# Column one-hots of the edge-count phase moved from the Vector engine to the Pool engine, with cell-end waits moved to the Scalar engine

A Trainium2 kernel in raw Bass, reviewed for correctness before it was run.

## The reference

~~~python
import numpy as np
import jax
import jax.numpy as jnp
def _softmax(x, axis=-1):
    return jax.nn.softmax(x, axis=axis)
def _gelu(x):
    return jax.nn.gelu(x, approximate=True)
def _silu(x):
    return jax.nn.silu(x)
def _sigmoid(x):
    return jax.nn.sigmoid(x)
def _layernorm(x, axis=-1, eps=1e-05):
    m = jnp.mean(x, axis=axis, keepdims=True)
    v = jnp.var(x, axis=axis, keepdims=True)
    return (x - m) / jnp.sqrt(v + eps)
def _scatter_add(tgt, idx, src, axis=0):
    return tgt.at[idx].add(src)
def _segment_sum(src, seg, n):
    return jax.ops.segment_sum(src, seg, n)
kernel_name = 'mk_gps_d1_gnn_r8_e2f42a'
def setup_inputs(seed: int=0):
    np.random.seed(seed)
    _w = jnp.asarray
    def _rec_inputs():
        import jax
        import jax.numpy as jnp
        _gk = jax.random.key(seed)
        x = -0.0003713 + 1 * jax.random.normal(jax.random.fold_in(_gk, 1), (6250, 256), jnp.float32)
        src = jax.random.randint(jax.random.fold_in(_gk, 2), (200000,), 0, 6250, jnp.int32)
        dst = jnp.minimum((6250 * jax.random.uniform(jax.random.fold_in(_gk, 3), (200000,)) ** 2.0).astype(jnp.int32), 49999)
        _o = jnp.argsort(dst, stable=True)
        src = src[_o]
        dst = dst[_o]
        return (x, src, dst)
    x, src, dst = _rec_inputs()
    def _L0_gnn_setup():
        import jax, jax.numpy as jnp
        import numpy as np
        N = 6250
        E = 200000
        D = 256
        H = 256
        EPS = 1e-05
        def _gnn_layer(x, row, col, W, b, g, beta):
            n = x.shape[0]
            neigh = x[col]
            agg = jax.ops.segment_sum(neigh, row, num_segments=n)
            deg = jax.ops.segment_sum(jnp.ones((row.shape[0],), x.dtype), row, num_segments=n)
            deg = jnp.maximum(deg, 1.0)[:, None]
            h = (x + agg / deg) @ W.T + b
            mu = jnp.mean(h, axis=-1, keepdims=True)
            var = jnp.mean(jnp.square(h - mu), axis=-1, keepdims=True)
            hn = (h - mu) * jax.lax.rsqrt(var + EPS) * g + beta
            return jax.nn.silu(hn)
        key = jax.random.key(seed)
        ks = jax.random.split(key, 12)
        x = jax.random.normal(ks[0], (N, D), dtype=jnp.float32)
        edge_index = jax.random.randint(ks[1], (2, E), 0, N, dtype=jnp.int32)
        s0 = 1.0 / np.sqrt(D)
        s1 = 1.0 / np.sqrt(H)
        W0 = jax.random.uniform(ks[2], (H, D), jnp.float32, -s0, s0)
        b0 = jax.random.uniform(ks[3], (H,), jnp.float32, -s0, s0)
        g0 = jnp.ones((H,), jnp.float32)
        beta0 = jnp.zeros((H,), jnp.float32)
        W1 = jax.random.uniform(ks[4], (H, H), jnp.float32, -s1, s1)
        b1 = jax.random.uniform(ks[5], (H,), jnp.float32, -s1, s1)
        g1 = jnp.ones((H,), jnp.float32)
        beta1 = jnp.zeros((H,), jnp.float32)
        return {'x': x, 'edge_index': edge_index, 'W0': W0, 'b0': b0, 'g0': g0, 'beta0': beta0, 'W1': W1, 'b1': b1, 'g1': g1, 'beta1': beta1}
    _L0_gnn_all = _L0_gnn_setup()
    _L0_gnn_in = {k: v for k, v in _L0_gnn_all.items() if k in ('W0', 'b0', 'g0', 'beta0', 'W1', 'b1', 'g1', 'beta1')}
    del _L0_gnn_all
    def _L0_mix_setup():
        import jax, jax.numpy as jnp
        import numpy as np
        HEADS, DIM_HEAD = (8, 64)
        EPS = 1e-05
        def instance_norm(t):
            mu = jnp.mean(t, axis=-1, keepdims=True)
            var = jnp.mean((t - mu) ** 2, axis=-1, keepdims=True)
            return (t - mu) * jax.lax.rsqrt(var + EPS)
        key = jax.random.key(seed)
        k1, k2, k3, k4 = jax.random.split(key, 4)
        B, N, D = (8, 1024, 256)
        inner = HEADS * DIM_HEAD
        x = jax.random.normal(k1, (B, N, D), jnp.float32)
        w_qkv = jax.random.normal(k2, (3 * inner, D), jnp.float32) / np.sqrt(D).astype(np.float32)
        w_out = jax.random.normal(k3, (D, inner), jnp.float32) / np.sqrt(inner).astype(np.float32)
        b_out = 0.01 * jax.random.normal(k4, (D,), jnp.float32)
        return {'x': x, 'w_qkv': w_qkv, 'w_out': w_out, 'b_out': b_out}
    _L0_mix_all = _L0_mix_setup()
    _L0_mix_in = {k: v for k, v in _L0_mix_all.items() if k in ('w_qkv', 'w_out', 'b_out')}
    del _L0_mix_all
    def _L0_ffn_setup():
        import math
        import jax, jax.numpy as jnp
        import numpy as np
        CAPACITY_FACTOR = 1.25
        TOP_K = 2
        LN_EPS = 1e-05
        def _layer_norm(x, gamma, beta):
            mu = jnp.mean(x, axis=-1, keepdims=True)
            var = jnp.var(x, axis=-1, keepdims=True)
            return (x - mu) * jax.lax.rsqrt(var + LN_EPS) * gamma + beta
        key = jax.random.key(seed)
        ks = jax.random.split(key, 4)
        B, S, D, F, E = (8, 512, 256, 512, 8)
        x = jax.random.normal(ks[0], (B, S, D), dtype=jnp.float32)
        Wr = jax.random.normal(ks[1], (D, E), dtype=jnp.float32) / np.sqrt(D)
        br = jnp.zeros((E,), jnp.float32)
        W1 = jax.random.normal(ks[2], (E, D, F), dtype=jnp.float32) / np.sqrt(D)
        b1 = jnp.zeros((E, F), jnp.float32)
        W2 = jax.random.normal(ks[3], (E, F, D), dtype=jnp.float32) / np.sqrt(F)
        b2 = jnp.zeros((E, D), jnp.float32)
        gamma = jnp.ones((D,), jnp.float32)
        beta = jnp.zeros((D,), jnp.float32)
        return {'x': x, 'Wr': Wr, 'br': br, 'W1': W1, 'b1': b1, 'W2': W2, 'b2': b2, 'gamma': gamma, 'beta': beta}
    _L0_ffn_all = _L0_ffn_setup()
    _L0_ffn_in = {k: v for k, v in _L0_ffn_all.items() if k in ('Wr', 'br', 'W1', 'b1', 'W2', 'b2', 'gamma', 'beta')}
    del _L0_ffn_all
    return {'x': x, 'src': src, 'dst': dst, 'L0_gnn_W0': _L0_gnn_in['W0'], 'L0_gnn_b0': _L0_gnn_in['b0'], 'L0_gnn_g0': _L0_gnn_in['g0'], 'L0_gnn_beta0': _L0_gnn_in['beta0'], 'L0_gnn_W1': _L0_gnn_in['W1'], 'L0_gnn_b1': _L0_gnn_in['b1'], 'L0_gnn_g1': _L0_gnn_in['g1'], 'L0_gnn_beta1': _L0_gnn_in['beta1'], 'L0_mix_w_qkv': _L0_mix_in['w_qkv'], 'L0_mix_w_out': _L0_mix_in['w_out'], 'L0_mix_b_out': _L0_mix_in['b_out'], 'L0_ffn_Wr': _L0_ffn_in['Wr'], 'L0_ffn_br': _L0_ffn_in['br'], 'L0_ffn_W1': _L0_ffn_in['W1'], 'L0_ffn_b1': _L0_ffn_in['b1'], 'L0_ffn_W2': _L0_ffn_in['W2'], 'L0_ffn_b2': _L0_ffn_in['b2'], 'L0_ffn_gamma': _L0_ffn_in['gamma'], 'L0_ffn_beta': _L0_ffn_in['beta']}
def reference(x, src, dst, L0_gnn_W0, L0_gnn_b0, L0_gnn_g0, L0_gnn_beta0, L0_gnn_W1, L0_gnn_b1, L0_gnn_g1, L0_gnn_beta1, L0_mix_w_qkv, L0_mix_w_out, L0_mix_b_out, L0_ffn_Wr, L0_ffn_br, L0_ffn_W1, L0_ffn_b1, L0_ffn_W2, L0_ffn_b2, L0_ffn_gamma, L0_ffn_beta):
    import jax
    import jax.numpy as jnp
    def _L0_gnn_ref(x, edge_index, W0, b0, g0, beta0, W1, b1, g1, beta1):
        import jax, jax.numpy as jnp
        import numpy as np
        N = 6250
        E = 200000
        D = 256
        H = 256
        EPS = 1e-05
        def _gnn_layer(x, row, col, W, b, g, beta):
            n = x.shape[0]
            neigh = x[col]
            agg = jax.ops.segment_sum(neigh, row, num_segments=n)
            deg = jax.ops.segment_sum(jnp.ones((row.shape[0],), x.dtype), row, num_segments=n)
            deg = jnp.maximum(deg, 1.0)[:, None]
            h = (x + agg / deg) @ W.T + b
            mu = jnp.mean(h, axis=-1, keepdims=True)
            var = jnp.mean(jnp.square(h - mu), axis=-1, keepdims=True)
            hn = (h - mu) * jax.lax.rsqrt(var + EPS) * g + beta
            return jax.nn.silu(hn)
        row, col = (edge_index[0], edge_index[1])
        x = _gnn_layer(x, row, col, W0, b0, g0, beta0)
        x = _gnn_layer(x, row, col, W1, b1, g1, beta1)
        return x
    def _L0_mix_ref(x, w_qkv, w_out, b_out):
        import jax, jax.numpy as jnp
        import numpy as np
        HEADS, DIM_HEAD = (8, 64)
        EPS = 1e-05
        def instance_norm(t):
            mu = jnp.mean(t, axis=-1, keepdims=True)
            var = jnp.mean((t - mu) ** 2, axis=-1, keepdims=True)
            return (t - mu) * jax.lax.rsqrt(var + EPS)
        B, N, _ = x.shape
        H, Dh = (HEADS, DIM_HEAD)
        qkv = jnp.einsum('bnd,ed->bne', x, w_qkv)
        q, k, v = jnp.split(qkv, 3, axis=-1)
        def to_heads(t):
            return t.reshape(B, N, H, Dh).transpose(0, 2, 1, 3)
        q, k, v = (to_heads(q), to_heads(k), to_heads(v))
        k = instance_norm(k)
        v = instance_norm(v)
        dots = jnp.einsum('bhnd,bhne->bhde', k, v)
        out = jnp.einsum('bhnd,bhde->bhne', q, dots) / N
        out = out.transpose(0, 2, 1, 3).reshape(B, N, H * Dh)
        return jnp.einsum('bne,de->bnd', out, w_out) + b_out
    def _L0_ffn_ref(x, Wr, br, W1, b1, W2, b2, gamma, beta):
        import math
        import jax, jax.numpy as jnp
        import numpy as np
        CAPACITY_FACTOR = 1.25
        TOP_K = 2
        LN_EPS = 1e-05
        def _layer_norm(x, gamma, beta):
            mu = jnp.mean(x, axis=-1, keepdims=True)
            var = jnp.var(x, axis=-1, keepdims=True)
            return (x - mu) * jax.lax.rsqrt(var + LN_EPS) * gamma + beta
        B, S, D = x.shape
        E = Wr.shape[1]
        N = B * S
        K = TOP_K
        logits = jnp.mean(x, axis=1) @ Wr + br
        routing_weights = jax.nn.softmax(logits, axis=-1)
        capacity = float(math.ceil(N * CAPACITY_FACTOR / E))
        expected_loads = routing_weights.sum(axis=0) * (N / B)
        scale = jnp.where(expected_loads > capacity, capacity / expected_loads, 1.0)
        routing_weights = jax.nn.softmax(routing_weights * scale, axis=-1)
        rw_tok = jnp.broadcast_to(routing_weights[:, None, :], (B, S, E)).reshape(N, E)
        top_w, top_i = jax.lax.top_k(rw_tok, K)
        top_w = jax.nn.softmax(top_w, axis=-1)
        xf = x.reshape(N, D)
        h = jax.nn.gelu(jnp.einsum('nd,edf->enf', xf, W1) + b1[:, None, :], approximate=False)
        y = jnp.einsum('enf,efd->end', h, W2) + b2[:, None, :]
        w_dense = jnp.zeros((N, E), x.dtype).at[jnp.arange(N)[:, None], top_i].add(top_w)
        out = jnp.einsum('ne,end->nd', w_dense, y).reshape(B, S, D)
        out = _layer_norm(out + x, gamma, beta)
        return out
    edge_index = jnp.stack([src, dst])
    xn = _layernorm(x, axis=-1)
    x = x + _L0_gnn_ref(xn, edge_index, L0_gnn_W0, L0_gnn_b0, L0_gnn_g0, L0_gnn_beta0, L0_gnn_W1, L0_gnn_b1, L0_gnn_g1, L0_gnn_beta1) + _L0_mix_ref(xn[None], L0_mix_w_qkv, L0_mix_w_out, L0_mix_b_out)[0]
    x = x + _L0_ffn_ref(_layernorm(x, axis=-1)[None], L0_ffn_Wr, L0_ffn_br, L0_ffn_W1, L0_ffn_b1, L0_ffn_W2, L0_ffn_b2, L0_ffn_gamma, L0_ffn_beta)[0]
    return x
_drawn_inputs = setup_inputs
def setup_inputs(seed=0):
    import zlib
    import numpy as np
    out = dict(_drawn_inputs(seed))
    spreads = {'L0_gnn_g0': (1.0, 0.2),
     'L0_gnn_beta0': (0.0, 0.1),
     'L0_gnn_g1': (1.0, 0.2),
     'L0_gnn_beta1': (0.0, 0.1),
     'L0_ffn_br': (0.0, 0.1),
     'L0_ffn_b1': (0.0, 0.393),
     'L0_ffn_b2': (0.0, 0.271),
     'L0_ffn_gamma': (1.0, 0.2),
     'L0_ffn_beta': (0.0, 0.1)}
    factors = {'L0_mix_b_out': 7.99}
    for name, (base, spread) in spreads.items():
        noise = np.random.default_rng([zlib.crc32(name.encode()), seed]).standard_normal(out[name].shape)
        drawn = base * np.exp(spread * noise) if base else spread * noise
        out[name] = jnp.asarray(drawn.astype(out[name].dtype))
    for name, factor in factors.items():
        out[name] = (out[name] * factor).astype(out[name].dtype)
    return out
~~~

## The kernel before

This version passed the check below.

Parts that the change does not touch are left out, as marked.

~~~python
from contextlib import ExitStack
import concourse.bass as bass
from concourse import mybir
F32 = mybir.dt.float32
F16 = mybir.dt.float16
BF16 = mybir.dt.bfloat16
I32 = mybir.dt.int32
U16 = mybir.dt.uint16
ALU = mybir.AluOpType
ACT = mybir.ActivationFunctionType
AX = mybir.AxisListType
P = 128
N = 6250
E = 200000
D = 256
DC = D // P
NT = 50
LAST = N // P
RB = LAST + 1
EC = 1564
NP = NT // 2
XW = 2 * D + 2
HEADS, DH = 8, 64
PAIRS = HEADS // 2
INNER = HEADS * DH
NE, F = 8, 512
FJ = 2 * F // P
EPS = 1e-5
X_SCALE = 2048.0
CAP = float(-(-N * 5 // (4 * NE)))
LG_W = 11
W = 1 << LG_W
LG_P = 7
LG_I = LG_W + LG_P
MARK = 1 << 30
ROW_SH, COL_SH, CB_SH = 20, 13, 7
GR = 512
NRG = -(-RB * P // GR)
NCB = RB
G = NRG * NCB
CELL_SH, KC_SH = 16, 9
PAD_NODE = NRG * GR
PADKEY = MARK | (G + 1) << CELL_SH
CELLS = RB << ROW_SH
HEAVY = NT - 1
HALF = NT // 2
CH = W // P
NCH = -(-E // P)
CONSTS = 14 + 8
STEPS = -(-(NCH + G - 1) // 4) * 4
NG = STEPS // 4
PB = [0, 128, 512, 1024, 1536, 2048, STEPS]
CW = 7
NBK = 4
RSLOTS = 8
IOTA = 640
assert W * P >= P * EC and RB <= 49 and G + 1 < 1 << 10 and NCB % CW == 0 and G < IOTA
assert NP % 4 == 1 and NP > 9 and RB == NT - 1 and N <= NCB * P and PAD_NODE >= RB * P
ROUNDS = 2 * LG_P
ROW_WINDOWS, FIRST_TICK, WINDOW_TICKS = 12, 18, 4
WINDOWS = [2] * ROW_WINDOWS + [0, 3, 0, 3, 0, 3, 1, 3, 1, 3, 2, 3, 2, 2]
WSTART = [sum(WINDOWS[:w]) for w in range(len(WINDOWS) + 1)]
assert WSTART[-1] == NT and len(WINDOWS) == ROW_WINDOWS + ROUNDS
def window_of(t):
    return next(w for w in range(len(WINDOWS)) if t < WSTART[w + 1])
def loaded(nc, ap, engine, most):
    return nc.values_load_multi_w_load_instructions(
        ap, engines=(engine,), min_val=1, max_val=most,
# ... lines 69 to 71 left out
M_AT, HEAVY_AT, WMAX_AT, SCALES_AT = 2, 22, 48, 132
OUT_AT = {**{140 + 8 * i: i for i in range(10)}, **{260 + 8 * i: 10 + i for i in range(11)},
          **{388 + 8 * i: 21 + i for i in range(4)}}
TABLE_AT = {424 + 5 * i: i for i in range(NP)}
PIECE_AT = {PB[q] // 4 - 31: q for q in range(1, len(PB) - 1)}
assert len(OUT_AT) == len(TABLE_AT) == NP and max(TABLE_AT) + 2 < NG
SPILL_AT = {n + 9: p for n, p in OUT_AT.items()}
XIN_AT = {n + 13: p + 2 for n, p in OUT_AT.items() if p + 2 < NP}
WRITE_AT = {n + 2: p for n, p in TABLE_AT.items()}
WLOAD_AT = {HEAVY_AT + 18: 0, **{WMAX_AT + 10 * k + 2: k + 1 for k in range(4)}}
REST_AT = 200
class Chain:
    def __init__(self, eng, sem):
        self.eng, self.sem, self.n, self.at = eng, sem, 0, 0
    def link(self, ins):
        ins.then_inc(self.sem, 1)
        self.n += 1
        self.eng.wait_ge(self.sem, self.at + self.n)
        if not isinstance(self.at, int):
            self.eng.nop(nofuse=True)
# ... lines 92 to 114 left out
def gps_layer(nc, x, src, dst, w0, b0, g0, be0, w1, b1, g1, be1, wq, wkv, wo, bo,
              wr, br, fw1, fb1, fw2, fb2, ga, be, out):
    ctx = ExitStack()
    with ctx:
        def sb(name, shape, dt=F32):
            return ctx.enter_context(nc.sbuf_tensor(name, shape, dt))
        def sem(name):
            return ctx.enter_context(nc.semaphore(name))
        counts = nc.dram_tensor("counts", [CELLS, 1], F16, kind="Internal").ap()
        spill = nc.dram_tensor("residual", [NT * P, D], F32, kind="Internal").ap()
        table = [nc.dram_tensor(f"table{n}", [NT * P, 2 * D], F16, kind="Internal").ap() for n in range(2)]
        slabs = counts.rearrange("(r w) o -> r (w o)", w=1 << COL_SH)
        rest = nc.dram_tensor("remainders", [RB << 2 * CB_SH, 1], F16, kind="Internal").ap()
        rests = rest.rearrange("(r w) o -> r (w o)", w=P)
        outer = sb("outer", [P, NT * XW // 2])
        xn = sb("xn", [P, NT * D])
        tabs = sb("tabs", [P, NT * XW // 2])
        ringf = sb("ring", [P, NT * P])
        big = sb("big", [P, 4096])
        xT = [sb(f"xT{b}", [P, 2 * D]) for b in range(2)]
        val = sb("val", [P, 4 * D], F16)
        stats = sb("stats", [P, NT * 6])
        mv = sb("mv", [P, NT * 2])
# ... lines 138 to 153 left out
        heavy = sb("heavy", [P, 8])
        hval = sb("heavy_value", [P, 2], F16)
        fsc = sb("product_scales", [P, 16])
        zsc = sb("z_scales", [P, 2])
        xs, res = outer[:, 0:NT * D], tabs[:, 0:NT * D]
        xtab = [b[:, :].bitcast(F16).rearrange("p (t c) -> p t c", c=XW) for b in (tabs, outer)]
        mean_acc = val[:, :].bitcast(F32)[:, 0:2 * D]
        e_src, e_dst = xn[:, 0:EC].bitcast(I32), xn[:, EC:2 * EC].bitcast(I32)
        e_t1, e_t2 = xn[:, 2 * EC:3 * EC].bitcast(I32), xn[:, 3 * EC:4 * EC].bitcast(I32)
        sort = [ringf[:, 0:W], ringf[:, W:2 * W]]
        zero_t = ringf[:, 6144:6208].bitcast(F16)
        chunk1 = ringf[:, 6208:6224]
        shift = ringf[:, 6272:6400]
        sgn = small[:, 302:304]
        iota16 = val[:, 0:IOTA]
        ones16, minus64 = val[:, IOTA:IOTA + 1], val[0:1, 656:784]
        place = val[0:1, 784:792].bitcast(U16)
        iota_c = outer[:, 11520:12032].bitcast(F16).rearrange("p (c k) -> p c k", k=8)
        field_i = [None, ringf[:, 2 * W:3 * W].bitcast(I32), outer[:, 7616:9664].bitcast(I32)]
        fields = outer[:, 0:3456].bitcast(F16).rearrange("p (a k e) -> p a k e", a=3, e=P)
        diff = outer[:, 4352:7616].bitcast(F16).rearrange("p (a k e) -> p a k e", a=3, e=P)
        chunk_end = outer[:, 12032:12049]
        chunk_end_q = outer[:, 12052:12069]
        cell_of = outer[:, 12072:12088]
        past = outer[:, 0:4352].bitcast(F16).rearrange("p (k t) -> p k t", t=512)
        upto = ringf[:, 0:5120].bitcast(F16).rearrange("p (k g) -> p k g", g=IOTA)
        row_v = outer[:, 7616:8640].rearrange("p (b t) -> p b t", b=2)
        col_v = outer[:, 8640:9152].bitcast(F16).rearrange("p (b t) -> p b t", b=2)
        cell1 = outer[0:1, 9664:10176].bitcast(U16).rearrange("p (b t) -> p b t", b=2)
        ends = outer[0:1, 10176:10496].bitcast(U16)
        step_bank = outer[0:1, 12384:12640].bitcast(U16)
        words = outer[0:1, 12640:12704].bitcast(U16).rearrange("p (b t) -> p b t", b=2)
        xin = [outer[:, 10496 + n * 512:10496 + (n + 1) * 512] for n in range(2)]
        hot_c = ringf[:, 0:1024].bitcast(F16).rearrange("p (b c k) -> p b c k", b=2, k=8)
        hot_r = [ringf[:, 1024 + n * 256:1280 + n * 256].bitcast(F16) for n in range(6)]
        hot_r += [outer[:, 9152 + n * 256:9408 + n * 256].bitcast(F16) for n in range(2)]
        held = ringf[:, 2560:6144].bitcast(F16).rearrange("p (b q c r) -> p b q c r", b=2, q=GR // P, r=P)
        hkeys = tabs[:, 0:W]
        h_a, h_b = tabs[:, 2048:4096], tabs[:, 4096:6144]
        eq = tabs[:, 6144:6144 + W // 2 + 1].bitcast(F16)
        quarter = tabs[:, 7200:7200 + W // 2].bitcast(F16)
        last = tabs[:, 8224:8224 + W // 2].bitcast(F16)
        vh = tabs[:, 9248:9248 + W // 2].bitcast(F16)
        r_first, r_eq = tabs[0:1, 10272:10400], tabs[0:1, 10400:10529]
        r_len, r_full, r_end = tabs[0:1, 10529:10657], tabs[0:1, 10657:10785], tabs[0:1, 10785:10914]
        carry = small[:, 300:301]
        hk = heavy[:, 0:1]
        h_cell, h_node, h_tmp, h_part = (heavy[:, n:n + 1].bitcast(I32) for n in (1, 2, 3, 4))
        h_f = small[:, 286:298]
        h_step = small[:, 272:284]
        wkv_s = tabs[:, 2048:4096]
        wq_s = tabs[:, 4096:5120]
        wo_s = tabs[:, 5120:6144]
        kv = [tabs[:, 6144 + n * 1024:6144 + (n + 1) * 1024] for n in range(4)]
        kv_sq = [tabs[:, 0:1024], tabs[:, 1024:2048], ringf[:, 4096:5120], ringf[:, 5120:6144]]
        kv_of = kv[0]
        m_s = tabs[:, 10240:11264]
        dots_s = tabs[:, 11264:11776]
        zeros = tabs[:, 11776:12288]
        fw_all = tabs[:, 2048:6144]
        g_s = big[:, 0:512]
        gw = [big[:, 512:1024], big[:, 1024:1536]]
        gvec = [(big[:, 1536:1792], big[:, 1792:2048]), (big[:, 2048:2304], big[:, 2304:2560])]
        fw1_in, fw2_in = ringf[:, 0:2048], ringf[:, 2048:4096]
        w1p = big[:, 0:2048].bitcast(F16).rearrange("p (h c) -> p h c", h=2)
        w2p = big[:, 2048:4096].bitcast(F16).rearrange("p (h c) -> p h c", h=2)
        xfp = xtab[1]
        hid = [ringf[:, 4096 + n * 512:4096 + (n + 1) * 512] for n in range(2)]
        hp = ringf[:, 0:2048].bitcast(F16).rearrange("p (s h c) -> p s h c", s=4, h=2)
        gab, beb = fvec[:, 0:D], fvec[:, D:2 * D]
        brow = [big[:, 2560:2816], big[:, 2816:3072]]
        b2two = xT[0][:, :]
        gwp = [w.bitcast(F16).rearrange("p (h c) -> p h c", h=2) for w in gw]
        bparts = [brow[l].bitcast(BF16) for l in range(2)]
        borow, b2row = big[0:1, 3072:3328], b2two[:, 0:D]
        stage = [big[:, 3328:3840], big[:, 0:512]]
        xTs = [t[:, :].bitcast(F16).rearrange("p (h c) -> p h c", h=2) for t in xT]
        slab = [ringf[:, n * 1600:(n + 1) * 1600].bitcast(F16).rearrange("p (c r) -> p c r", r=P) for n in range(4)]
        iota_b = small[:, 50:100]
        mean_all, var_all = mv[:, 0:NT], mv[:, NT:2 * NT]
        mean_s, mean_row = ringf[:, 0:D], ringf[0:1, D:2 * D]
        ps = ctx.enter_context(nc.psum_tensor("banks", [P, 4096], F32))
        bank = [ps[:, n * 512:(n + 1) * 512] for n in range(8)]
        def stats_of(n, b, q):
            k = n // 2 * 48 + b * 24
# ... lines 239 to 257 left out
        def both(ap):
            return ap.unsqueeze(1).to_broadcast([P, 2, D])
        def tile(buf, t, n=1):
            return buf[:, bass.ds(t * D, n * D)]
        s_edges, s_w, s_wmix = sem("edges_in"), sem("weights_in"), sem("mix_weights_in")
        s_x = sem("x_in")
        s_const = sem("constants")
        s_pre = sem("pool_steps")
        s_zt, s_zeroed, s_junk, s_padk = sem("zero_tile"), sem("remainders_cleared"), sem("quarters"), sem("pad_keys")
        s_rows, s_turned, s_evict = sem("rows_sorted"), sem("keys_transposed"), sem("keys_copied_by_act")
        s_run, s_runt = sem("run_facts"), sem("run_facts_transposed")
        s_heavy, s_hcell = sem("heavy_cells"), sem("heavy_cells_written")
        s_dec, s_conv = sem("key_fields"), sem("key_fields_as_f16")
        s_first, s_firstp, s_diff = sem("first_steps"), sem("first_steps_shifted"), sem("field_differences")
        s_past, s_piece, s_ready = sem("chunks_past"), sem("piece_product"), sem("piece_ready")
        s_upto, s_uptop, s_ends = sem("cells_reached"), sem("cell_ends_product"), sem("cell_ends")
        s_hot, s_step, s_free = sem("one_hots"), sem("steps_done"), sem("cell_banks_free")
        s_gate, s_done = sem("groups_open"), sem("cells_done")
        s_cell, s_held = sem("cells_copied"), [sem("cells_stored0"), sem("cells_stored1")]
        s_xin, s_spill = [sem("x_pair_in0"), sem("x_pair_in1")], [sem("residual_out0"), sem("residual_out1")]
        s_dve = sem("dve_chain")
        block = ctx.enter_context(nc.Block())
        s_sc = sem("table_scales")
        s_sq1, s_rs1, s_nmr, s_nrm = sem("ln1_var"), sem("ln1_std"), sem("ln1_scale"), sem("ln1_done")
        s_hi = sem("table1_high")
        s_lo = [sem("table0_low"), sem("table1_low")]
        s_tab = [sem("table0_written"), sem("table1_written")]
        s_hrow = [sem("heavy_rows0"), sem("heavy_rows1")]
        s_wc = sem("kv_weights_centred")
        s_mtp, s_mxT, s_kvp, s_kvc, s_kvq, s_kvr, s_kvs, s_kn, s_dots = (
            sem("mix_transposed"), sem("mix_xT"), sem("kv_product"), sem("kv_copied"), sem("kv_squares"),
            sem("kv_var"), sem("kv_std"), sem("k_scaled"), sem("dots_added"))
        s_dd, s_mp, s_mc, s_gp, s_gc = (sem("dots_diag"), sem("m_product"), sem("m_copied"),
# ... lines 291 to 320 left out
        FN_GROUPS = LAST // 4
# ... lines 322 to 331 left out
        def _(sp):
# ... lines 333 to 341 left out
            for l, (w, g, b, r) in enumerate(((w0, g0, be0, b0), (w1, g1, be1, b1))):
                sp.dma_start(gw[l].rearrange("p (c e) -> p c e", c=DC), w.rearrange("(c p) e -> p c e", p=P)).then_inc(s_w, 16)
                sp.dma_start(gvec[l][0], g.to_broadcast([P, D])).then_inc(s_w, 16)
                sp.dma_start(gvec[l][1], b.to_broadcast([P, D])).then_inc(s_w, 16)
                sp.dma_start(brow[l], r.to_broadcast([P, D])).then_inc(s_w, 16)
            sp.dma_start(borow, bo).then_inc(s_w, 16)
            sp.dma_start(wr_s[:, :].rearrange("p (c e) -> p c e", c=DC), wr.rearrange("(c p) e -> p c e", p=P)).then_inc(s_w, 16)
            sp.dma_start(br_s[:, :], br).then_inc(s_w, 16)
            sp.wait_ge(s_zt, 1)
            sp.dma_start(rests.rearrange("(b p) c -> p b c", p=P), zero_t.unsqueeze(1).to_broadcast([P, RB, P])).then_inc(s_zeroed, 16)
            def x_pair(p):
                sp.dma_start(two(xin[p % 2]), x[p * 2 * P:(p + 1) * 2 * P, :].rearrange("(t p) d -> p t d", p=P)).then_inc(s_xin[p % 2], 16)
            sp.wait_ge(s_conv, 3)
            x_pair(0)
            x_pair(1)
            sp.dma_start(gab, ga.to_broadcast([P, D])).then_inc(s_fvec, 16)
            sp.dma_start(beb, be.to_broadcast([P, D])).then_inc(s_fvec, 16)
            def weights_in(n):
                if n == 0:
# ... lines 361 to 377 left out
            def write_table(l, p):
                sp.wait_ge(s_lo[l], p + 1)
                sp.dma_start(table[l][bass.ds(p * 2 * P, 2 * P), :].rearrange("(t p) c -> p t c", p=P),
                             xtab[l][:, bass.ds(p * 2, 2), 0:2 * D]).then_inc(s_tab[l], 16)
            q = -1
            for n in range(NG):
# ... lines 384 to 393 left out
                if n * 4 == PB[q + 1]:
                    q += 1
                    sp.wait_ge(s_ready, q + 1)
                u = n * 4 + 3 - PB[q]
                cell, = loaded(nc, cell1[:, q % 2, u:u + 1], mybir.EngineType.SP, G + 1)
# ... lines 399 to 420 left out
            sp.wait_ge(s_hcell, 16)
            sp.wait_ge(s_step, STEPS)
            for p in range(3):
                load_slabs(0, p)
# ... lines 425 to 438 left out
            for k, v in enumerate(chosen):
                sp.dma_start(fw1_in[:, k * 1024:(k + 1) * 1024].rearrange("p (c f) -> p c f", c=DC),
                             fw1[bass.ds(v, 1), :, :].rearrange("o (c p) f -> p (o c) f", p=P)).then_inc(s_fw1, 16)
                sp.dma_start(small[:, 80 + 4 * k:84 + 4 * k], fb1[bass.ds(v, 1), :, :].rearrange("o p c -> p (o c)")).then_inc(s_fw1, 16)
            for k, v in enumerate(chosen):
                sp.dma_start(fw2_in[:, k * 1024:(k + 1) * 1024].rearrange("p (c f) -> p c f", c=F // P),
                             fw2[bass.ds(v, 1), :, :].rearrange("o (c p) f -> p (o c) f", p=P)).then_inc(s_fw2, 16)
                sp.dma_start(b2two[:, k * D:(k + 1) * D], fb2[bass.ds(v, 1), :].to_broadcast([P, D])).then_inc(s_fw2, 16)
            with sp.Fori(0, FN_GROUPS) as g:
                sp.wait_ge(s_out, g + 1)
                sp.dma_start(out[bass.ds(g * 4 * P, 4 * P), :].rearrange("(t p) d -> p t d", p=P),
                             tile(xn, g * 4, 4).rearrange("p (t d) -> p t d", d=D)).then_inc(s_fdma, 16)
            sp.wait_ge(s_out, FN_GROUPS + 1)
# ... lines 452 to 454 left out
        def _(pool):
# ... lines 456 to 469 left out
            pool.affine_select(out=valid[:, :], in_=valid[:, :], compare_op=ALU.is_ge, fill=0.0, base=N - LAST * P - 1,
                               pattern=[[0, 1]], channel_multiplier=-1).then_inc(s_const, 1)
            pool.affine_select(out=shift, in_=shift, compare_op=ALU.not_equal, fill=1.0, base=1,
                               pattern=[[-1, P]], channel_multiplier=1).then_inc(s_const, 1)
            pool.iota(sgn[:, 0:1].bitcast(I32), [[0, 1]], base=0, channel_multiplier=1).then_inc(s_const, 1)
            pool.memset(eps_c[:, :], EPS).then_inc(s_const, 1)
            pool.iota(iota16, [[1, IOTA]], base=0, channel_multiplier=0, allow_small_or_imprecise_dtypes=True).then_inc(s_const, 1)
            pool.memset(ones16, 1.0).then_inc(s_const, 1)
            pool.memset(minus64, -64.0).then_inc(s_const, 1)
            for n in range(8):
                pool.memset(place[:, n:n + 1], 4 ** n).then_inc(s_const, 1)
            pool.iota(chunk1, [[1, CH]], base=1, channel_multiplier=CH, allow_small_or_imprecise_dtypes=True).then_inc(s_const, 1)
            pool.wait_ge(s_dots, NT + 1)
            pool.memset(quarter, 0.25).then_inc(s_junk, 1)
            pool.wait_ge(s_zeroed, 16)
            pool.wait_ge(s_ends, 1)
            for g in range(G):
                if g == REST_AT:
                    pool.wait_ge(s_heavy, 1)
                    pool.indirect_dma_start(rest, bass.IndirectOffsetOnAxis(ap=h_cell, axis=0), hval[:, 0:1], None).then_inc(s_hcell, 16)
                end, = loaded(nc, ends[:, g:g + 1], mybir.EngineType.Pool, STEPS)
                pool.wait_ge(s_step, end)
                pool.sem_inc(s_done, 1)
            def affine(l, p):
                pool.wait_ge(s_nr[l], p + 1)
                pool.nop(nofuse=True)
                pool.tensor_tensor(two(tile(xn, p * 2, 2)), two(tile(xn, p * 2, 2)), both(gvec[l][1]),
                                   op=ALU.add).then_inc(s_gb[l], 1)
            def heavy_rows(l):
                pool.wait_ge(s_tab[l], NP * 16)
                pool.indirect_dma_start(xtab[l][:, HEAVY, 0:2 * D], None, table[l],
                                        bass.IndirectOffsetOnAxis(ap=h_node, axis=0)).then_inc(s_hrow[l], 16)
            heavy_rows(0)
            with pool.Fori(0, NP) as p:
                affine(0, p)
            heavy_rows(1)
            def sum_rows(p):
                pool.wait_ge(s_xf, p + 1)
                pool.nop(nofuse=True)
                if isinstance(p, int) and p == 0:
                    pool.tensor_copy(mean_acc, tile(xn, 0, 2)).then_inc(s_macc, 1)
                else:
# ... lines 512 to 531 left out
        def _(act):
            act.wait_ge(s_const, CONSTS)
            def norm(t):
                act.activation(tile(xn, t), tile(xs, t), ACT.Identity, bias=nmr[:, t:t + 1], scale=rstd[:, t:t + 1]).then_inc(s_nrm, 1)
            def mix_xT(t):
                act.wait_ge(s_mtp, t + 1)
                if t >= 2:
                    act.wait_ge(s_kvp, t - 1)
                act.activation(xT[t % 2][:, 0:D], bank[6][:, 0:D], ACT.Copy).then_inc(s_mxT, 1)
            def kv_copies(t):
                act.wait_ge(s_kvp, t + 1)
# ... lines 543 to 580 left out
            for n in range(ROUNDS):
                to = sort[1 - home[n]]
                act.wait_ge(s_turned, 2 * n + 1)
                if n % 2 == 0:
                    (turned, plain), (turned_ps, plain_ps) = flipped(to[:, 0:1024], n // 2), flipped(ps[:, 0:1024], n // 2)
                    act.activation(turned, turned_ps, ACT.Copy, scale=-1.0)
                    for o, i in zip(plain, plain_ps):
                        ins = act.activation(o, i, ACT.Copy)
                else:
                    ins = act.activation(to[:, 0:1024], ps[:, 0:1024], ACT.Copy)
                ins.then_inc(s_evict, 1)
                w = ROW_WINDOWS + n
                window(w)
                if n < ROUNDS - 1:
                    kv_stds(w)
            assert normed == NT
            act.wait_ge(s_nrm, NT)
            act.activation(iota_c, iota16[:, 0:P].unsqueeze(2).to_broadcast([P, P, 8]), ACT.Copy, scale=0.5).then_inc(s_conv, 1)
            for n, (a, scale) in enumerate(((0, 1.0), (2, 64.0), (1, 0.5))):
                act.wait_ge(s_dec, n + 1)
                act.activation(fields[:, a, 1:CH + 1, :], (sort[1 - home[ROUNDS]].bitcast(I32) if a == 0 else field_i[a]).rearrange("p (k e) -> p k e", e=P),
                               ACT.Copy, scale=scale).then_inc(s_conv, 1)
            kv_stds(ROW_WINDOWS + ROUNDS - 1)
            act.activation(hkeys, sort[home[ROUNDS]], ACT.Copy).then_inc(s_conv, 1)
            for g in range(G):
                b, c = g // CW % 2, g % CW
                act.wait_ge(s_done, g + 1)
                if c == 0 and g >= 2 * CW:
                    act.wait_ge(s_held[b], g // (2 * CW) * 16)
                cell_bank = bank[(g + 1) % NBK]
                act.activation(held[:, b, :, c, :], cell_bank.rearrange("p (q r) -> p q r", r=P), ACT.Copy, scale=0.25).then_inc(s_cell, 1)
                act.activation(cell_bank, cell_bank, ACT.Copy, scale=0.0).then_inc(s_free, 1)
                if c == CW - 1:
                    rg, cb = g // NCB, g % NCB - c
                    q = min(GR // P, RB - rg * (GR // P))
                    act.wait_ge(s_cell, g + 1)
                    act.dma_start(slabs[rg * GR:rg * GR + q * P, cb * P:(cb + CW) * P].rearrange("(q p) c -> p q c", p=P),
                                  held[:, b, 0:q, :, :].rearrange("p q c r -> p q (c r)")).then_inc(s_held[b], 16)
            def table_high(l, p):
                act.activation(xtab[l][:, bass.ds(p * 2, 2), 0:D], two(tile(xn, p * 2, 2)), ACT.Copy,
                               scale=scale_c[:, l:l + 1]).then_inc(s_hi, 1)
            def zT(l, p, b):
                act.wait_ge(s_zt_[l], p + 1)
# ... lines 624 to 627 left out
                act.nop(nofuse=True)
                act.activation(xTs[b][:, 0, :], bank[4 + b], ACT.Copy, scale=zsc[:, l:l + 1]).then_inc(s_zc[l], 1)
            def h_rows(l, p, b):
                act.wait_ge(s_h[l], p + 1)
                act.nop(nofuse=True)
                act.activation(tile(xn, p * 2, 2), bank[6 + b], ACT.Copy, scale=fsc[:, 12 + l:13 + l]).then_inc(s_hc[l], 1)
            def deviations(n, p, b):
                act.wait_ge(s_var[n], p + 1)
# ... lines 636 to 641 left out
            def xfT(p):
                act.wait_ge(s_ft, p + 1)
                act.activation(xfp[:, p * 2:p * 2 + 2, 0:D], two(bank[p % 4]), ACT.Copy, scale=X_SCALE).then_inc(s_fc, 1)
            for n in range(2):
                act.wait_ge(s_spill[n], sum(p % 2 == n for p in range(NP)) * 16)
# ... lines 647 to 676 left out
            for k in range(2):
                act.activation(w1p[:, 0, k * 1024:(k + 1) * 1024], fw1_in[:, k * 1024:(k + 1) * 1024], ACT.Copy,
                               scale=fsc[:, 0:1]).then_inc(s_w1h, 1)
            for k in range(2):
                act.wait_ge(s_w2t, k + 1)
                act.activation(w2p[:, 0, k * 1024:(k + 1) * 1024], fw2_in[:, k * 1024:(k + 1) * 1024], ACT.Copy).then_inc(s_w2h, 1)
            act.activation(small[:, 316:317], small[:, 317:318], ACT.Gelu)
            def gelus(g, nt, before):
                w = nt * P
                for j in range(FJ):
# ... lines 687 to 691 left out
                    act.activation(hid[j % 2][:, 0:w], bank[4 + j % 4][:, 0:w], ACT.Gelu,
                                   bias=small[:, 80 + j:81 + j], scale=fsc[:, 10:11]).then_inc(s_gelu, 1)
                    act.wait_ge(s_gelu, n + 1)
                    if j == 3 and (not isinstance(g, int) or g > 0):
# ... lines 696 to 698 left out
                    act.nop(nofuse=True)
                    act.activation(hp[:, j % 4, 0, 0:w], hid[j % 2][:, 0:w], ACT.Copy, scale=fsc[:, 2:3]).then_inc(s_hhi, 1)
                    if j == 4 and before:
                        std(g - 1)
# ... lines 703 to 712 left out
        def _(pe):
            mm = pe.matmul
            PARTS = ((0, 0), (0, 1), (1, 0))
# ... lines 716 to 789 left out
            m.then_inc(s_uptop, 1)
            pe.wait_ge(s_ends, 1)
            zeros16 = zeros.bitcast(F16)
            for n in range(NBK):
# ... lines 794 to 816 left out
            def run_turn(n):
                pe.wait_ge(s_run, n + 1)
                if n == 0:
                    pe.wait_ge(s_conv, 5)
                    pe.transpose(bank[7][0:1, 0:P], hkeys[:, 0:1], ident[:, :])
                    m = pe.transpose(bank[7][0:1, P:2 * P], hkeys[:, W - 1:W], ident[:, :])
# ... lines 823 to 844 left out
            def out_product(p):
# ... lines 846 to 851 left out
                m.then_inc(s_op, 1)
            def banks_of_steps(at):
                if at.shape[-1] == 2:
                    at = at.bitcast(I32)
                return nc.values_load_multi_w_load_instructions(
                    at, engines=(mybir.EngineType.PE,), skip_runtime_bounds_check_because="used under masks of two bits alone")[1][0]
            q = -1
            for n in range(NG):
                t0 = n * 4
                if t0 == PB[q + 1]:
                    q += 1
                    pe.wait_ge(s_ready, q + 1)
                if t0 % 16 == 0:
                    u = (t0 - PB[q]) // 8
                    word = banks_of_steps(words[:, q % 2, u:u + min(16, STEPS - t0) // 8])
                pe.wait_ge(s_gate, n + 1)
                pe.wait_ge(s_hot, n + 1)
                for t in range(t0, t0 + 4):
                    k, j = divmod(t % 16, 5)
                    if j == 0 and k:
                        word = word >> 10
                    at = (word & (NBK - 1 << 2 * j)) * (512 >> 2 * j)
                    mm(ps[:, bass.ds(at, 512)], hot_c[:, t // 8 % 2, :, t % 8], hot_r[t % RSLOTS],
                       start=False, stop=False, skip_group_check=True).then_inc(s_step, 1)
                for first_n, piece in PIECE_AT.items():
                    if 0 <= n - first_n - 1 <= CH:
                        if n == first_n + 1:
                            pe.wait_ge(s_ready, piece)
                            pe.wait_ge(s_oa, sum(o < n for o in OUT_AT))
                        piece_part(piece, n - first_n - 1)
                if n in (M_AT, M_AT + 4):
                    m_products((n - M_AT) // 4)
                if n == M_AT + 8:
                    g_products()
                if n in (HEAVY_AT + 1, HEAVY_AT + 5, HEAVY_AT + 9, HEAVY_AT + 13):
                    run_turn((n - HEAVY_AT) // 4)
                if n == SCALES_AT - 1:
                    weight_scales()
# ... lines 890 to 1056 left out
        def _(dve):
# ... lines 1058 to 1102 left out
            def centre_kv():
# ... lines 1104 to 1106 left out
                link(dve.tensor_scalar(small[:, 0:32], small[:, 0:32], -1.0 / DH, None, op0=ALU.mult))
                dve.tensor_tensor(wg, wg, small[:, 0:32].unsqueeze(2).to_broadcast([P, 32, DH]), op=ALU.add).then_inc(s_wc, 1)
                dve.memset(zeros, 0.0).then_inc(s_wc, 1)
                link(dve.memset(dots_s, 0.0))
            def kv_norms(w):
# ... lines 1112 to 1126 left out
                for t in range(WSTART[w], WSTART[w + 1]):
                    k = b + 96 + (t - WSTART[w]) * 8
                    dve.wait_ge(s_kvc, t + 1)
                    kg = kv[t % 4][:, 0:512].rearrange("p (g e) -> p g e", e=DH)
                    dve.tensor_tensor(kg, kg, msc[:, k:k + 8].unsqueeze(2).to_broadcast([P, 8, DH]), op=ALU.mult).then_inc(s_kn, 1)
            def beside_rows(tick):
                if tick == FIRST_TICK - 3:
# ... lines 1134 to 1199 left out
            for n, a in enumerate((0, 2, 1)):
                dve.wait_ge(s_conv, n + 2)
                if a < 2:
                    ins = dve.tensor_tensor(diff[:, a, :, :], fields[:, a, 1:CH + 2, :], fields[:, a, 0:CH + 1, :], op=ALU.subtract)
# ... lines 1204 to 1210 left out
            def chunks_past(q, j):
# ... lines 1212 to 1215 left out
                of = chunk_end_q if q else chunk_end
                dve.tensor_scalar(past[:, j, 0:n], iota16[:, 0:n], of[:, j:j + 1], None, op0=ALU.is_ge).then_inc(s_past, 1)
            def piece_rows(q):
                n = PB[q + 1] - PB[q]
# ... lines 1220 to 1228 left out
                with nc.allow_low_precision(reason="whole numbers below 2 ** 16"):
                    dve.tensor_reduce(words[:, q % 2, 0:n // 8], eights, axis=AX.X, op=ALU.add).then_inc(s_ready, 1)
                dve.wait_ge(s_ready, q + 1)
            dve.wait_ge(s_conv, 5)
            for j in range(CH + 1):
                chunks_past(0, j)
# ... lines 1235 to 1240 left out
            dve.scalar_tensor_tensor(ends[:, 512:G], iota16[0:1, 512:G], 1.0, bank[2][0:1, 0:G - 512],
                                     op0=ALU.add, op1=ALU.add).then_inc(s_ends, 1)
            def dots_diagonal():
                dve.wait_ge(s_dots, NT + 1)
# ... lines 1245 to 1257 left out
            def runs(n):
                if n == 0:
                    dve.wait_ge(s_gc, 1)
                    dve.memset(r_eq, 0.0)
                    dve.memset(r_end, 0.0)
                    dve.tensor_tensor(eq[:, 1:W], hkeys[:, 1:W], hkeys[:, 0:W - 1], op=ALU.is_equal).then_inc(s_run, 1)
                    return
                dve.wait_ge(s_runt, n)
                if n == 1:
                    link(dve.tensor_copy(r_first, bank[7][0:1, 0:P]))
                    dve.tensor_tensor(r_eq[:, 1:P], r_first[:, 1:P], bank[7][0:1, P:2 * P - 1], op=ALU.is_equal).then_inc(s_run, 1)
                elif n == 2:
                    dve.tensor_copy(eq[:, 0:1], bank[7][:, 256:257])
# ... lines 1271 to 1383 left out
            def beside_steps(n):
# ... lines 1385 to 1393 left out
                if n == M_AT + 11:
                    g_copy()
                if n >= HEAVY_AT and (n - HEAVY_AT) % 4 == 0 and n <= HEAVY_AT + 16:
                    runs((n - HEAVY_AT) // 4)
                if n >= WMAX_AT and (n - WMAX_AT) % 10 == 0 and n < WMAX_AT + 40:
                    weights_max((n - WMAX_AT) // 10)
                if n == SCALES_AT:
                    weight_scales()
                if n - 3 in OUT_AT:
                    mixed_xT(OUT_AT[n - 3])
                if n - 7 in OUT_AT:
                    mixed(OUT_AT[n - 7])
                if n in TABLE_AT:
                    table0(TABLE_AT[n])
            q = 0
            for t in range(STEPS):
                if t % 4 == 0:
                    if t == PB[q + 1]:
                        q += 1
                    beside_steps(t // 4)
                u = t - PB[q]
                if t % 8 == 0:
                    if t >= 16:
                        dve.wait_ge(s_step, t - 8)
                    dve.tensor_tensor(hot_c[:, t // 8 % 2, :, :], iota_c,
                                      col_v[:, q % 2, u:u + 8].unsqueeze(1).to_broadcast([P, P, 8]), op=ALU.is_equal)
                if t % 4 == 0 and t >= RSLOTS:
                    dve.wait_ge(s_step, t - RSLOTS + 4)
                ins = dve.tensor_scalar(hot_r[t % RSLOTS], iota16[:, 0:GR], row_v[:, q % 2, u:u + 1], None, op0=ALU.is_equal)
                if t % 4 == 3:
                    ins.then_inc(s_hot, 1)
            def table_low(l, p):
                dve.wait_ge(s_hi, p + 1)
                dve.nop(nofuse=True)
                dve.scalar_tensor_tensor(xtab[l][:, bass.ds(p * 2, 2), D:2 * D], two(tile(xn, p * 2, 2)), scale_c[:, l:l + 1],
                                         xtab[l][:, bass.ds(p * 2, 2), 0:D], op0=ALU.mult, op1=ALU.subtract).then_inc(s_lo[l], 1)
            for n in range(2):
                dve.wait_ge(s_spill[n], sum(p % 2 == n for p in range(NP)) * 16)
            dve.wait_ge(s_step, STEPS)
            dve.wait_ge(s_cell, G)
            dve.memset(xtab[1][:, :, 2 * D:XW], 1.0)
            def z_tile(l, p, b, q):
# ... lines 1436 to 1442 left out
                agg = bank[(b if l == 0 else 1 - b) * 2 + q]
                u = small[:, bass.ds(t, 1)]
                if l == 0:
                    link(dve.tensor_scalar(uinv[:, bass.ds(t, 1)], agg[:, D:D + 1], 0.25, None, op0=ALU.max))
                    link(dve.reciprocal(uinv[:, bass.ds(t, 1)], uinv[:, bass.ds(t, 1)]))
                    link(dve.tensor_scalar(u, uinv[:, bass.ds(t, 1)], unscale_c[:, 0:1], None, op0=ALU.mult))
                dve.scalar_tensor_tensor(stage[b][:, q * D:(q + 1) * D], agg[:, 0:D], u, tile(xn, t),
                                         op0=ALU.mult, op1=ALU.add).then_inc(s_z[l], 1)
# ... lines 1451 to 1638 left out
def kernel(**inputs):
# ... lines 1640 to 1664 left out
    args = {n: nc.dram_tensor(f"in_{n}", v.shape, mybir.dt.from_np(v.dtype), kind="ExternalInput").ap() for n, v in arrays.items()}
    out = nc.dram_tensor("out", (NT * P, D), F32, kind="ExternalOutput").ap()
# ... lines 1667 to 1670 left out
~~~

## The change

The Vector engine built both one-hot operands of every counting matmul, and the column ones in blocks of eight with a strided layout. The change lets Pool build one contiguous column one-hot per step in a ring of 16 slots, from a short `iota_c` and an F32 `col_v`, and signals each group of four through `s_hotc`. Pool no longer relays cell ends through `s_done`: the Scalar engine reads `ends` itself and waits on `s_step`. The space for the wider `col_v` comes from moving two `hot_r` slots into `big`.

~~~diff
--- before.py
+++ after.py
@@ -167,9 +167,9 @@
         sgn = small[:, 302:304]
         iota16 = val[:, 0:IOTA]
         ones16, minus64 = val[:, IOTA:IOTA + 1], val[0:1, 656:784]
         place = val[0:1, 784:792].bitcast(U16)
-        iota_c = outer[:, 11520:12032].bitcast(F16).rearrange("p (c k) -> p c k", k=8)
+        iota_c = outer[:, 11520:11584].bitcast(F16)
         field_i = [None, ringf[:, 2 * W:3 * W].bitcast(I32), outer[:, 7616:9664].bitcast(I32)]
         fields = outer[:, 0:3456].bitcast(F16).rearrange("p (a k e) -> p a k e", a=3, e=P)
         diff = outer[:, 4352:7616].bitcast(F16).rearrange("p (a k e) -> p a k e", a=3, e=P)
         chunk_end = outer[:, 12032:12049]
@@ -177,17 +177,17 @@
         cell_of = outer[:, 12072:12088]
         past = outer[:, 0:4352].bitcast(F16).rearrange("p (k t) -> p k t", t=512)
         upto = ringf[:, 0:5120].bitcast(F16).rearrange("p (k g) -> p k g", g=IOTA)
         row_v = outer[:, 7616:8640].rearrange("p (b t) -> p b t", b=2)
-        col_v = outer[:, 8640:9152].bitcast(F16).rearrange("p (b t) -> p b t", b=2)
+        col_v = outer[:, 8640:9664].rearrange("p (b t) -> p b t", b=2)
         cell1 = outer[0:1, 9664:10176].bitcast(U16).rearrange("p (b t) -> p b t", b=2)
         ends = outer[0:1, 10176:10496].bitcast(U16)
         step_bank = outer[0:1, 12384:12640].bitcast(U16)
         words = outer[0:1, 12640:12704].bitcast(U16).rearrange("p (b t) -> p b t", b=2)
         xin = [outer[:, 10496 + n * 512:10496 + (n + 1) * 512] for n in range(2)]
-        hot_c = ringf[:, 0:1024].bitcast(F16).rearrange("p (b c k) -> p b c k", b=2, k=8)
+        hot_c = ringf[:, 0:1024].bitcast(F16).rearrange("p (s c) -> p s c", c=P)
         hot_r = [ringf[:, 1024 + n * 256:1280 + n * 256].bitcast(F16) for n in range(6)]
-        hot_r += [outer[:, 9152 + n * 256:9408 + n * 256].bitcast(F16) for n in range(2)]
+        hot_r += [big[:, 3328 + n * 256:3584 + n * 256].bitcast(F16) for n in range(2)]
         held = ringf[:, 2560:6144].bitcast(F16).rearrange("p (b q c r) -> p b q c r", b=2, q=GR // P, r=P)
         hkeys = tabs[:, 0:W]
         h_a, h_b = tabs[:, 2048:4096], tabs[:, 4096:6144]
         eq = tabs[:, 6144:6144 + W // 2 + 1].bitcast(F16)
@@ -271,9 +271,9 @@
         s_first, s_firstp, s_diff = sem("first_steps"), sem("first_steps_shifted"), sem("field_differences")
         s_past, s_piece, s_ready = sem("chunks_past"), sem("piece_product"), sem("piece_ready")
         s_upto, s_uptop, s_ends = sem("cells_reached"), sem("cell_ends_product"), sem("cell_ends")
         s_hot, s_step, s_free = sem("one_hots"), sem("steps_done"), sem("cell_banks_free")
-        s_gate, s_done = sem("groups_open"), sem("cells_done")
+        s_gate, s_hotc = sem("groups_open"), sem("column_one_hots")
         s_cell, s_held = sem("cells_copied"), [sem("cells_stored0"), sem("cells_stored1")]
         s_xin, s_spill = [sem("x_pair_in0"), sem("x_pair_in1")], [sem("residual_out0"), sem("residual_out1")]
         s_dve = sem("dve_chain")
         block = ctx.enter_context(nc.Block())
@@ -481,16 +481,24 @@
             pool.iota(chunk1, [[1, CH]], base=1, channel_multiplier=CH, allow_small_or_imprecise_dtypes=True).then_inc(s_const, 1)
             pool.wait_ge(s_dots, NT + 1)
             pool.memset(quarter, 0.25).then_inc(s_junk, 1)
             pool.wait_ge(s_zeroed, 16)
+            pool.wait_ge(s_conv, 2)
             pool.wait_ge(s_ends, 1)
-            for g in range(G):
-                if g == REST_AT:
+            q = -1
+            for t in range(STEPS):
+                if t == PB[q + 1]:
+                    q += 1
+                    pool.wait_ge(s_ready, q + 1)
+                if t == (HEAVY_AT + 20) * 4:
                     pool.wait_ge(s_heavy, 1)
                     pool.indirect_dma_start(rest, bass.IndirectOffsetOnAxis(ap=h_cell, axis=0), hval[:, 0:1], None).then_inc(s_hcell, 16)
-                end, = loaded(nc, ends[:, g:g + 1], mybir.EngineType.Pool, STEPS)
-                pool.wait_ge(s_step, end)
-                pool.sem_inc(s_done, 1)
+                u = t - PB[q]
+                if t % 4 == 0 and t >= 16:
+                    pool.wait_ge(s_step, t - 12)
+                ins = pool.tensor_scalar(hot_c[:, t % 16, :], iota_c, col_v[:, q % 2, u:u + 1], None, op0=ALU.is_equal)
+                if t % 4 == 3:
+                    ins.then_inc(s_hotc, 1)
             def affine(l, p):
                 pool.wait_ge(s_nr[l], p + 1)
                 pool.nop(nofuse=True)
                 pool.tensor_tensor(two(tile(xn, p * 2, 2)), two(tile(xn, p * 2, 2)), both(gvec[l][1]),
@@ -594,18 +602,20 @@
                 if n < ROUNDS - 1:
                     kv_stds(w)
             assert normed == NT
             act.wait_ge(s_nrm, NT)
-            act.activation(iota_c, iota16[:, 0:P].unsqueeze(2).to_broadcast([P, P, 8]), ACT.Copy, scale=0.5).then_inc(s_conv, 1)
+            act.activation(iota_c, iota16[:, 0:P], ACT.Copy, scale=0.5).then_inc(s_conv, 1)
             for n, (a, scale) in enumerate(((0, 1.0), (2, 64.0), (1, 0.5))):
                 act.wait_ge(s_dec, n + 1)
                 act.activation(fields[:, a, 1:CH + 1, :], (sort[1 - home[ROUNDS]].bitcast(I32) if a == 0 else field_i[a]).rearrange("p (k e) -> p k e", e=P),
                                ACT.Copy, scale=scale).then_inc(s_conv, 1)
             kv_stds(ROW_WINDOWS + ROUNDS - 1)
             act.activation(hkeys, sort[home[ROUNDS]], ACT.Copy).then_inc(s_conv, 1)
+            act.wait_ge(s_ends, 1)
             for g in range(G):
+                end, = loaded(nc, ends[:, g:g + 1], mybir.EngineType.Activation, STEPS)
                 b, c = g // CW % 2, g % CW
-                act.wait_ge(s_done, g + 1)
+                act.wait_ge(s_step, end)
                 if c == 0 and g >= 2 * CW:
                     act.wait_ge(s_held[b], g // (2 * CW) * 16)
                 cell_bank = bank[(g + 1) % NBK]
                 act.activation(held[:, b, :, c, :], cell_bank.rearrange("p (q r) -> p q r", r=P), ACT.Copy, scale=0.25).then_inc(s_cell, 1)
@@ -864,15 +874,16 @@
                 if t0 % 16 == 0:
                     u = (t0 - PB[q]) // 8
                     word = banks_of_steps(words[:, q % 2, u:u + min(16, STEPS - t0) // 8])
                 pe.wait_ge(s_gate, n + 1)
+                pe.wait_ge(s_hotc, n + 1)
                 pe.wait_ge(s_hot, n + 1)
                 for t in range(t0, t0 + 4):
                     k, j = divmod(t % 16, 5)
                     if j == 0 and k:
                         word = word >> 10
                     at = (word & (NBK - 1 << 2 * j)) * (512 >> 2 * j)
-                    mm(ps[:, bass.ds(at, 512)], hot_c[:, t // 8 % 2, :, t % 8], hot_r[t % RSLOTS],
+                    mm(ps[:, bass.ds(at, 512)], hot_c[:, t % 16, :], hot_r[t % RSLOTS],
                        start=False, stop=False, skip_group_check=True).then_inc(s_step, 1)
                 for first_n, piece in PIECE_AT.items():
                     if 0 <= n - first_n - 1 <= CH:
                         if n == first_n + 1:
@@ -1411,13 +1422,8 @@
                     if t == PB[q + 1]:
                         q += 1
                     beside_steps(t // 4)
                 u = t - PB[q]
-                if t % 8 == 0:
-                    if t >= 16:
-                        dve.wait_ge(s_step, t - 8)
-                    dve.tensor_tensor(hot_c[:, t // 8 % 2, :, :], iota_c,
-                                      col_v[:, q % 2, u:u + 8].unsqueeze(1).to_broadcast([P, P, 8]), op=ALU.is_equal)
                 if t % 4 == 0 and t >= RSLOTS:
                     dve.wait_ge(s_step, t - RSLOTS + 4)
                 ins = dve.tensor_scalar(hot_r[t % RSLOTS], iota16[:, 0:GR], row_v[:, q % 2, u:u + 1], None, op0=ALU.is_equal)
                 if t % 4 == 3:
~~~

## The check

The check is the build for the chip, then a run in the instruction-level simulator with its race detector on. The run must end, and the outputs must be finite and agree with the reference within bounds. The ways it can end:

A. it passes
B. a data race: two accesses to the same memory (SBUF, PSUM or DRAM) that nothing orders, a PSUM bank conflict among them
C. a semaphore race: a wait that different increments can meet, or an increment or clear that is not ordered with a wait and can change what the wait sees
D. deadlock or hang: instructions wait on each other for ever, whether the build finds the cycle, the simulator stops, or the run times out
E. NaN or inf turns up in an output or on the way
F. wrong values: finite, but they differ from the reference by more than the check allows
G. a read of memory that was never written or still holds another tile's data, or an access out of bounds
H. the build refuses the kernel: no space, an operand or instruction that the hardware rules do not allow, or a check of the builder such as low-precision accumulation
I. the chip stops the program with an error

## The review, before the run

**`hot_c` ring (Pool writes, PE reads).** PE waits `pe.wait_ge(s_hotc, n + 1)`. Pool increments once per four steps, so 2200 steps give 550 increments for NG = 550 groups. Reuse: at t % 4 == 0 Pool waits `s_step >= t - 12`. Slots t..t+3 were last read by steps t-16..t-13, and step t-13 completes at count t-12, so the bound is exact. The size is 1024 words = 16 × 128 F16.

First use: `ringf[:, 0:1024]` held `sort` and `upto`. Pool waits `s_ends`, which DVE raises after the `upto` product and after `s_conv` 5. Safe.

**`col_v` (DVE writes, Pool now reads).** Pool waits `s_ready >= q + 1` at each `PB` boundary, and `s_ready` rides on the last DVE instruction of `piece_rows`. The new hazard is DVE refilling a half that Pool still reads. Piece 2 reuses half 0 no earlier than group 97, and Pool reads piece 0 only for t < 128. At group n DVE has waited for `s_step` of at least about 4n-8, PE waited `s_hotc` before those steps, and Pool's reads precede `s_hotc`. Ordered transitively, with a wide margin.

**Layout.** `col_v` now spans 8640:9664 of `outer` and ends where `cell1` starts. It overlaps `field_i[2]`, which ACT has consumed before `s_conv` 5. `iota_c` at 11520:11584 begins where `xin` ends and holds 128 F16. It is complete at `s_conv` 1, and Pool waits for 2.

**`hot_r` slots 6 and 7 in `big[:, 3328:3840]`.** This is exactly `stage[0]`. The visible user, `z_tile`, runs on DVE after `dve.wait_ge(s_step, STEPS)`. The other views of `big` live in this phase (`g_s`, `gw`, `gvec`, `brow`, `borow`) end at 3328. `w2p` comes later. An elided helper using `stage[0]` as scratch during the steps would race with PE. `stage[1]` aliases `g_s`, which is live then, so such use is unlikely.

**`ends` (ACT now loads it).** ACT waits `s_ends` first. G = 13 × 49 = 637 halfwords fit in 640. The region is next overwritten as `xtab[1]` after `dve.wait_ge(s_cell, G)`, which follows ACT's last load. `s_step` has one incrementer, PE in order, so each register wait has one meaning.

**Register wait ahead of a compute instruction.** Elsewhere in the visible code, a register-valued wait on a compute engine is followed by `nop(nofuse=True)` (`Chain.link`, `affine`, `zT`, `h_rows`, `table_low`). Here `act.wait_ge(s_step, end)` precedes `act.activation(held...)` with no such nop; Pool's old form was followed by a `sem_inc`. If fusing a register wait into an activation is illegal, the build refuses. Nothing shown states that rule. This place deserves the least trust.

**Deadlock.** Pool stops at t = 168 (group 42) for `s_heavy`. `runs(4)` sits at group 38, and DVE can get past it with the 42 groups Pool has already produced, so the wait is met. That holds if `s_heavy` is raised in `runs(4)`, which is elided. The ACT, SP gate and PE loop is the same as before minus one hop. ACT did no work between `s_conv` 5 and the first cell before either.

**Heavy-cell scatter.** It still follows `s_zeroed` and `s_heavy`, and SP still waits `s_hcell`.

**Banks.** ACT reads a cell bank only after `s_step >= end`, and PE re-enters it only after `s_free` through `s_gate`. Unchanged.

**Hardware rules.** Pool's operands are all SBUF. The Trainium skill's GPSIMD Engine Reference forbids Pool PSUM access, and its VectorE page lets a pointer scalar keep its own dtype. `is_equal` with an F32 pointer on Pool looks legal.

**Numerics.** The column values that match are multiples of 0.5 up to 63.5, exact in F16 and F32, so these matches are unaffected by the wider `col_v`.

**Leftovers.** `REST_AT` is unused. A use of `s_done` in the elided lines would fail at build, but none is likely.

Chances: A 58, B 11, C 2, D 6, E 1, F 5, G 2, H 14, I 1.

Forecast: A

## The result

The version passed the check. It also gave the right result on a Trainium2 chip.

## An earlier try

An earlier version of this change failed with a data race:

~~~text
RaceCondition: Single-core race (core 0)
WRITE(ring) without proper synchronization with prior op READ(ring) which is PE instruction #796, but this WRITE is only synchronized with PE instructions through #795.
Prior Instruction I-12592 :  PE Matmult wait:S[keys_copied_by_act]>=14 out=[dt.float32@banks_set+512:[[4096, 1], [1, 512]]] in=[dt.float16@ring_set:[[12800, 128], [1, 512]], dt.float16@val_set+640:[[1024, 128], [1, 1]]] start_tensor_calc=True stop_tensor_calc=False tile_size=(128, 32) tile_position=(0, 0) 
Current Instruction I-3315 :  PL TensorScalarPtr wait:S[piece_ready]>=1 out=[dt.float16@ring_set:[[12800, 128], [1, 128]]] in=[dt.float16@outer_set+23040:[[25700, 128], [1, 128]], dt.float32@outer_set+8640:[[12850, 128], [1, 1]]] op0=AluOpType.is_equal reverse0=False op1=AluOpType.bypass reverse1=False apply_transpose=False is_tensor_scalar_addr=False is_scalar_tensor_tensor=False is_tensor_tensor_scan=False negate_second_output=False 
~~~

From that version to this one:

~~~diff
--- before.py
+++ after.py
@@ -477,18 +477,19 @@
             pool.memset(ones16, 1.0).then_inc(s_const, 1)
             pool.memset(minus64, -64.0).then_inc(s_const, 1)
             for n in range(8):
                 pool.memset(place[:, n:n + 1], 4 ** n).then_inc(s_const, 1)
             pool.iota(chunk1, [[1, CH]], base=1, channel_multiplier=CH, allow_small_or_imprecise_dtypes=True).then_inc(s_const, 1)
             pool.wait_ge(s_dots, NT + 1)
             pool.memset(quarter, 0.25).then_inc(s_junk, 1)
             pool.wait_ge(s_zeroed, 16)
             pool.wait_ge(s_conv, 2)
+            pool.wait_ge(s_ends, 1)
             q = -1
             for t in range(STEPS):
                 if t == PB[q + 1]:
                     q += 1
                     pool.wait_ge(s_ready, q + 1)
                 if t == (HEAVY_AT + 20) * 4:
                     pool.wait_ge(s_heavy, 1)
                     pool.indirect_dma_start(rest, bass.IndirectOffsetOnAxis(ap=h_cell, axis=0), hval[:, 0:1], None).then_inc(s_hcell, 16)
                 u = t - PB[q]
~~~

## Which parts matter

Each of these was run through the same check:

- the change without its part at lines 598 to 598 (from `act.activation(iota_c, iota16[:, 0:P].unsqueeze(2).to_broadcast([P, P,`) of the kernel before: was refused by the build ("AssertionError: activation free size mismatch: AP[0] has 128 elements per partition, AP[1] has 1024 elements per partition /   line 1673, in kernel: gps_layer(nc, **args, out=out) /   line 539, in gps_layer: @block.scalar")

## Why

The change gives Pool a buffer that DVE used to fill, so the waits that DVE had already passed no longer cover those writes, and waits on Pool's path must.

**First write of `hot_c`.** `hot_c` is `ringf[:, 0:1024]`, and `upto` is `ringf[:, 0:5120]`. PE reads `upto` for the cell-ends product. In the old kernel DVE built `hot_c` further down its stream than its use of the product's result for `ends`. Pool has no such order of its own.

The earlier try shows the slip. Without `pool.wait_ge(s_ends, 1)`, Pool's last wait before its first write was `s_ready`, and its earlier waits on `s_dots`, `s_zeroed` and `s_conv` did not cover the product either. Its `TensorScalarPtr` write to the ring was ordered with PE only through instruction #795, while #796 reads 512 F16 values from the start of the ring. The other operand at `val` offset 640 is `ones16`. The detector reported a data race.

The added wait closes it. `s_ends` rises on `dve.scalar_tensor_tensor(ends[:, 512:G], ...)`, which reads the product from `bank[2]`. DVE has also passed `dve.wait_ge(s_conv, 5)` by then, so ACT's reads of `sort` in the ring are over. `pool.wait_ge(s_conv, 2)` is therefore implied by `s_ends`. Removing it alone was not run.

**Reuse of the 16 slots.** At each t divisible by 4 from 16 on, Pool waits `s_step` at least t - 12. The group writes slots last read by steps t-16 to t-13, and step t-13 brings the count to t-12. The bound is exact. A wait for t - 16 would leave four reads unordered; this was not run.

**PE against Pool.** The 2200 steps make 550 groups. `s_hotc` gets one increment per group and PE waits `n + 1`, so the counts match. The increment on the fourth instruction must cover the three before it, and the detector accepted that.

**`col_v` halves.** Piece 2 refills half 0 only after `PIECE_AT` group 97, while Pool finishes half 0 at step 127, in group 31. DVE's waits on `s_step` carry the order through PE's wait on `s_hotc`.

**The `s_heavy` wait.** In code order, Pool's wait stands at t = 168, group 42; DVE's `runs(4)` stands at group 38. The line that raises `s_heavy` is not printed; what follows takes it to be in `runs(4)`. With Pool stopped there, its one-hots suffice for 168 steps. DVE's slot wait at t = 152 needs only 148, so DVE gets past group 38. By the same arithmetic, a Pool wait at group 30 would leave PE at 120 steps and DVE stuck at t = 128, short of `runs(4)`. That variant was not run.

**Cell ends on ACT.** ACT waits `s_ends` before loading `ends`, then waits `s_step` on the loaded value. In the printed lines nothing but PE's counting matmuls increments `s_step`. The build accepted the register wait directly ahead of the activation.

**`iota_c`.** Keeping the old broadcast write was refused by the build, with 128 elements against 1024. The run shows that this line and the new view belong together, and nothing about timing.

The evidence does not settle which elided lines use `big[:, 3328:3840]` during the steps; the pass shows only that no conflict was reported. No run isolates the slot wait, the wider `col_v`, or the placement of the `s_heavy` wait.

## On a chip

The chip run gave the right result, so numerical agreement there is shown for that run and not only in the simulator. What stays open is speed: the Trainium skill's SBUF page says that a 2-port Vector instruction and a Pool instruction lock each other out of a shared port pair, and DVE and Pool now build one-hots side by side. No timing is shown.

## The review in hindsight

The forecast was right. The step that decided it was "First use: `ringf[:, 0:1024]` held `sort` and `upto`. Pool waits `s_ends`, which DVE raises after the `upto` product and after `s_conv` 5." The earlier try failed at that very place when the wait was missing. The review named the old occupants of the bytes and tied them to a line.

The ring arithmetic also holds: "step t-13 completes at count t-12, so the bound is exact." So does the count that lets DVE get past group 38 while Pool waits at group 42.

The place called least trustworthy, the register-valued wait ahead of an ACT activation without a `nop`, turned out to be accepted. The review said itself that nothing shown states such a rule, yet most of its 14 for H appears to rest there. The first `hot_c` write was the more fragile place, since one wait line alone separates it from a race. The review closed it in two sentences without saying that the other waits on Pool's path, `s_ready` among them, would not be enough.

## What to carry to other kernels

When a write moves from one engine to another, list the earlier users of the same bytes under every alias, and check which waits on the new engine cover each of them, on every engine that used the bytes. The waits that the old engine had passed do not move with the instruction. A wait for the input data (`s_ready` here) does not by itself show that the destination is free; the earlier try failed on just that.
